# A change to a kernel

A Trainium2 kernel in raw Bass. Each change is traced through the code before it is run; then its result is given, and at the end why.

## The inputs

The reference program's inputs, by name, type and shape:

~~~text
x: float32 [3125, 16]
src: int32 [103125]
dst: int32 [103125]
edge_attr_16: float32 [103125, 16]
edge_attr_6: float32 [103125, 6]
edge_type_8: int32 [103125]
L0_gnn_W1: float32 [16, 48]
L0_gnn_b1: float32 [48]
L0_gnn_W2: float32 [48, 32]
L0_gnn_b2: float32 [32]
L0_gnn_Wfc: float32 [32, 16]
L0_gnn_bfc: float32 [16]
L1_gnn_kW1: float32 [6, 128]
L1_gnn_kb1: float32 [128]
L1_gnn_kW2: float32 [128, 128]
L1_gnn_kb2: float32 [128]
L1_gnn_kW3: float32 [128, 256]
L1_gnn_kb3: float32 [256]
L1_gnn_root_W: float32 [4, 16, 16]
L1_gnn_root_b: float32 [4, 16]
L2_gnn_W1: float32 [8, 16, 32]
L2_gnn_root1: float32 [16, 32]
L2_gnn_b1: float32 [32]
L2_gnn_W2: float32 [8, 32, 16]
L2_gnn_root2: float32 [32, 16]
L2_gnn_b2: float32 [16]
L3_gnn_W_msg: float32 [16, 256]
L3_gnn_b_msg: float32 [256]
L3_gnn_W_attn: float32 [16, 256]
L3_gnn_b_attn: float32 [256]
~~~

## The kernel

This version passes the check below. Parts that the changes do not touch are left out, as marked.

~~~python
from contextlib import ExitStack
import concourse.bass as bass
from concourse import mybir
F32 = mybir.dt.float32
F16 = mybir.dt.float16
BF16 = mybir.dt.bfloat16
I32 = mybir.dt.int32
ALU = mybir.AluOpType
ACT = mybir.ActivationFunctionType
AX_X = mybir.AxisListType.X
P = 128
N, E, LAT = 3125, 103125, 16
NP, NT = 125, 25
COLS = -(-E // P)
CH = 26
NCH = COLS // CH
# ... lines 17 to 24 left out
J3 = 13
N3 = COLS // J3
CC = 256
STAGES = [("gcn1", 16, "plain"), ("gcn2", 32, "plain")] + [(f"nnconv{i}", 16, "mlp") for i in range(DEPTH)] \
    + [("rgcn1", 32, "weighted"), ("rgcn2", 16, "weighted")]
NEAR, FAR = 5, 5
BLOCK = NEAR * P
PICK = {"gcn1": (10, 2), "gcn2": (12, 4)}
PICK.update({f"nnconv{i}": (8, 2) for i in range(DEPTH)})
MAXPICK = max(m for m, _ in PICK.values())
assert BLOCK * FAR >= N
assert NP * NT == N and NCH * CH == COLS and N3 * J3 == COLS and NCH % 2 == 1
# ... lines 37 to 45 left out
def over_chunks3(eng, body):
    body(0, 0)
    body(1, 1)
    with eng.Fori(1, N3 // 2 - 1) as turn:
        body(turn * 2, 0)
        body(turn * 2 + 1, 1)
    body(N3 - 2, 0)
    body(N3 - 1, 1)
# ... lines 54 to 65 left out
def known(k):
    return isinstance(k, int)
def half(k):
    return k // 2
def build(nc, x, src, srcT, dst, ends, etype, eaT, efT, W1, b1, W2, b2, Wfc, bfc, kW1, kb1, kW2, kb2, kW3, kb3,
          rootW, rootb, RW1, Rroot1, Rb1, RW2, Rroot2, Rb2, Wm, bm, Wa, ba, out, upto=9):
    with ExitStack() as ctx:
        def sb(name, shape, dt=F32):
            return ctx.enter_context(nc.sbuf_tensor(name, shape, dt))
        def sem(name):
            return ctx.enter_context(nc.semaphore(name))
        def dram(name, shape, dt=F32):
            return nc.dram_tensor(name, shape, dt, kind="Internal").ap()
        table16 = dram("table16", [N, 16])
        table32 = dram("table32", [N, 32])
        rel32 = dram("rel32", [N * REL, 32])
        rel16 = dram("rel16", [N * REL, 16])
        sums16 = dram("sums16", [P * COLS, 16])
        sums32 = dram("sums32", [P * COLS, 32])
        dst_rows = dram("dst_rows", [P, COLS])
        end_index = dram("end_index", [P, COLS], I32)
        neg_flags = dram("neg_flags", [P, COLS])
        attn_table = dram("attn_table", [N, 3 * CC])
        pick_index = dram("pick_index", [COLS * P], F16)
        h2_dram = dram("h2_dram", [KD, COLS * P])
        rel_index = dram("rel_index", [P, COLS], I32)
        tables = [table16, table32] + [table16] * DEPTH + [rel32, rel16]
# ... lines 93 to 99 stand in the diff
        deg = sb("deg", [NP, NT])
        dinv = sb("dinv", [NP, NT])
        inv_deg = sb("inv_deg", [NP, NT])
        X = sb("X", [NP, NT, 16])
        nodes = sb("nodes", [NP, NT, 16])
        pace = sb("pace", [1, 2])
        chain = sb("chain", [P, P])
        fix_index = sb("fix_index", [P, 1], I32)
        end_of = sb("end_of", [P, 2, J3], I32)
        W1s = sb("W1s", [16, 48]); W2s = sb("W2s", [48, 32]); Wfcs = sb("Wfcs", [32, 16])
        b1s = sb("b1s", [NP, 48]); b2s = sb("b2s", [NP, 32]); bfcs = sb("bfcs", [NP, 16])
        kW1s = sb("kW1s", [6, KD]); kW2s = sb("kW2s", [KD, KD]); kW3s = sb("kW3s", [KD, CC])
        kb1s = sb("kb1s", [KD, 1]); kb2s = sb("kb2s", [KD, 1])
        kb3s = sb("kb3s", [1, CC]); kb3p = sb("kb3p", [1, 3, CC], BF16); kb3r = sb("kb3r", [1, 2, CC])
        kb3w = sb("kb3w", [3, 2, CC], BF16)
        ones3 = sb("ones3", [3, P], BF16)
        rootWs = sb("rootWs", [16, DEPTH, 16]); rootbs = sb("rootbs", [NP, DEPTH, 16])
        RW1s = sb("RW1s", [16, REL, 32]); Rroot1s = sb("Rroot1s", [16, 32]); Rb1s = sb("Rb1s", [NP, 32])
        RW2s = sb("RW2s", [32, REL, 16]); Rroot2s = sb("Rroot2s", [32, 16]); Rb2s = sb("Rb2s", [NP, 16])
        index = sb("index", [P, 2, CH], I32)
        ARENA = 40700
# ... lines 121 to 127 stand in the diff
            for d in shape:
                n *= d
            full = n
            if dt in (BF16, F16):
# ... lines 132 to 138 stand in the diff
            if len(shape) == 2:
                v = v.rearrange("p (a b) -> p a b", a=shape[0])
            if len(shape) == 3:
                v = v.rearrange("p (a b c) -> p a b c", a=shape[0], b=shape[1])
            return v
        rows = [[carve(P, CH, 32) for _ in range(2)] for _ in range(1)][0]
        scan_in = carve(P, 32, CH + 1)
        scan_flag = carve(P, 32, CH + 1)
        scan_out = carve(P, 32, CH + 1)
        scanned_rows = [carve(P, CH, 32) for _ in range(2)]
        h1s = [carve(KD, 2 * P) for _ in range(H_RING)]
        shared = at[0]
        ysb = carve(NP, NT, CC)
        at[0] = shared
        h2s = [carve(KD, CH * P) for _ in range(2)]
        hot = [carve(P, NEAR, MAXPICK * P, dt=BF16) for _ in range(2)]
        table_f = carve(P, FAR * NEAR, 32)
        table_r = carve(P, FAR * NEAR, 32)
        table_p = [carve(P, FAR * NEAR, 32, dt=BF16) for _ in range(3)]
        pick_in = [carve(P, MAXPICK * P, dt=F16) for _ in range(2)]
        kept = [carve(P, 480) for _ in range(2)]
        feat = carve(NP, NT, 48)
        shared = at[0]
        prod = [carve(P, 2, CC) for _ in range(2)]
        agg = carve(NP, NT, 32)
        tmp = carve(NP, NT, 48)
        featT = carve(48, N)
        far_off = [carve(P, MAXPICK * P, dt=BF16) for _ in range(2)]
        rest_ = at[0]
        at[0] = shared
        eaTs = [carve(6, CH * P) for _ in range(2)]
        at[0] = rest_
        stat = sb("stat", [NP, 4, NT]); stat3 = sb("stat3", [1, 1])
        at[0] = 0
# ... lines 173 to 177 left out
        relf = [carve(P, COLS) for _ in range(REL)]
        relsum = [carve(P, COLS) for _ in range(REL)]
# ... lines 180 to 186 left out
        iota_n = carve(P, N + 1, dt=I32)
        node_row = carve(P, N + 1)
        edge_rows = [carve(NP, COLS) for _ in range(2)]
        hits = carve(NP, COLS); hits_n = carve(P, N + 1)
        small = carve(P, 64)
        firstrow_i = carve(P, P, dt=I32); lastrow_i = carve(P, P, dt=I32)
        firstrow = carve(P, P); lastrow = carve(P, P)
        iota_c = carve(P, P, dt=I32); colno = carve(P, P)
        intake = carve(P, P); intake2 = carve(P, P)
        nexti = carve(P, 1, dt=I32)
        part_i = carve(P, 1, dt=I32)
        want_i = carve(NP, NT + 1, dt=I32); want = carve(NP, NT + 1)
        rowno_f = carve(NP, NT + 1); rowno = carve(NP, NT + 1, dt=I32)
        lower = carve(NP, NT + 1)
        lastf = carve(P, 2, REL)
        inout = carve(P, 2, REL)
        nodeq = carve(NP, NT); nodeq2 = carve(NP, NT); nodeq3 = carve(NP, NT)
# ... lines 204 to 213 stand in the diff
        efTs = [carve(17, J3 * P) for _ in range(2)]
        zeros = carve(NP, 3 * CC)
        neg_in = [carve(P, J3) for _ in range(2)]
        Wcat = carve(17, 2, CC)
        at[0] = 0
        lastT = carve(P, 3, 2 * P)
        chainT = carve(P, 2 * P); peakT = carve(P, 2 * P); decT = carve(P, 2 * P); riseT = carve(P, 2 * P)
        denT = carve(P, 2 * P); numT = carve(P, 2 * P)
        shiftT = carve(P, 3, 2 * (P + 1))
        cin = carve(P, 3, CC); own = carve(P, 3 * CC); both = carve(P, 3 * CC)
        ea_ = carve(P, CC); eb_ = carve(P, CC)
        assert at[0] <= 2 * CC * (J3 + 1)
        at[0] = AFTER_PEAK
        node_att = carve(NP, NT, 2 * CC)
        nohas = carve(NP, NT)
        at[0] = 2 * CC * (J3 + 1) * 2
        summed = carve(NP, NT, 16); summed2 = carve(NP, NT, 16)
        colfirst, collast, nextfirst, spanval, partno, ones1, spaneq, spanneg = (small[:, i:i + 1] for i in range(8))
        ps = ctx.enter_context(nc.psum_tensor("ps", [P, 8, 512], F32))
# ... lines 233 to 238 left out
        paced = sem("paced")
# ... lines 240 to 263 left out
        hot_made = sem("hot_made"); picked = sem("picked"); masked = sem("masked"); kept_rows = sem("kept_rows")
        h2_stored = [sem(f"h2_stored{s}") for s in range(2)]; h2_loaded = [sem(f"h2_loaded{s}") for s in range(2)]
        pre_dma = sem("pre_dma"); pre_gather = [sem("pre_gather0"), sem("pre_gather1")]
        nexti_cleared = sem("nexti_cleared"); kb3_split = sem("kb3_split"); dstf_made = sem("dstf_made")
        relidx_made = sem("relidx_made"); rowno_made = sem("rowno_made"); below_made = sem("below_made")
        ends_counted = sem("ends_counted")
        pre_pe = sem("pre_pe"); pre_pe2 = sem("pre_pe2"); pre_pool = sem("pre_pool")
        out_done = sem("out_done")
        L3_loaded = [sem(f"L3_loaded{s}") for s in range(2)]
        end_loaded = [sem(f"end_loaded{s}") for s in range(2)]
        zeroed = sem("zeroed"); zeros_made = sem("zeros_made"); Wcat_loaded = sem("Wcat_loaded")
        x_gathered = [sem(f"x_gathered{s}") for s in range(2)]
# ... lines 276 to 283 stand in the diff
        tail_gather = sem("tail_gather"); tail_scatter = sem("tail_scatter"); tail_ready = sem("tail_ready")
        shift_made = sem("shift_made"); own_cleared = sem("own_cleared"); fixed = sem("fixed")
        endidx_made = sem("endidx_made"); negf_made = sem("negf_made")
        DENSE = [(16, [(W1s[:, :], 48, 2)]), (48, [(W2s[:, :], 32, 2)]), (32, [(Wfcs[:, :], 16, 2)])] \
            + [(16, [(rootWs[:, i, :], 16, 7)]) for i in range(DEPTH)] \
            + [(16, [(Rroot1s[:, :], 32, 4)]), (32, [(Rroot2s[:, :], 16, 4)])]
        REL_W = {7: (RW1s[:, :, :].rearrange("p r c -> p (r c)"), 256), 8: (RW2s[:, :, :].rearrange("p r c -> p (r c)"), 128)}
        GROUP = 4
        NG = -(-NT // GROUP)
        def dense_out(bank, width, t):
            per = 512 // width
            return ps[0:NP, bank + t // per, (t % per) * width:(t % per + 1) * width]
        def dense_all(bank, width):
            per = 512 // width
            for t0 in range(0, NT, per):
                n = min(per, NT - t0)
                yield t0, n, ps[0:NP, bank + t0 // per, 0:n * width].rearrange("p (t c) -> p t c", c=width)
# ... lines 301 to 334 left out
        def _(sp):
            for to, frm in LOADS:
                sp.dma_start(to, frm).then_inc(loaded, 16)
# ... lines 338 to 354 left out
            for st, (name, C, kind) in enumerate(STAGES[:upto]):
                sums = sums16 if C == 16 else sums32
                sums_v = sums.rearrange("(p k u) c -> p k (u c)", k=NCH, u=CH)
# ... lines 358 to 370 left out
                m, _ = PICK.get(name, (0, 0))
                D = CH - m
                if m:
                    sp.wait_ge(table_written, 16 * (st + 1))
                    full = N // P
# ... lines 376 to 378 left out
                    sp.dma_start(tf[0:N - full * P, full, :], tables[st][full * P:N, :]).then_inc(table_back, 16)
# ... lines 380 to 387 left out
                def body(k, s):
                    if not isinstance(k, int) or k >= 2:
                        sp.wait_ge(gathered[s], half(k) * (16 * D) + gb[s])
                    elif st:
                        sp.wait_ge(gathered[s], gb[s])
                    sp.dma_start(index[:, s, :], idx_v[:, k, :]).then_inc(index_loaded[s], 16)
                    more = m and (not known(k) or k + 1 < NCH)
                    if more and (not known(k) or st or k >= 1):
                        sp.wait_ge(hot_made, k * NEAR + NEAR * NCH * st)
                    if st == 0 and (not known(k) or k >= 2):
                        sp.wait_ge(h1_ready, k * PAIRS - PAIRS)
                    if kind == "mlp":
                        if not known(k) or k >= 2:
# ... lines 401 to 428 left out
            for half_, (w, b) in enumerate(((Wa, ba), (Wm, bm))):
                sp.dma_start(Wcat[0:16, half_, :], w).then_inc(Wcat_loaded, 16)
                sp.dma_start(Wcat[16:17, half_, :], b.rearrange("(a n) -> a n", a=1)).then_inc(Wcat_loaded, 16)
            sp.wait_ge(zeros_made, 1)
            for t in range(NT):
                sp.dma_start(attn_table[t * NP:(t + 1) * NP, :], zeros).then_inc(zeroed, 16)
            src3 = src.rearrange("p (k u) -> p k u", u=J3)
            end3 = end_index.rearrange("p (k u) -> p k u", u=J3)
            neg3 = neg_flags.rearrange("p (k u) -> p k u", u=J3)
            ef3 = efT.rearrange("c (k n) -> c k n", k=N3)
            def load_end(k, s):
                if not known(k) or k >= 2:
                    sp.wait_ge(scattered, k * (16 * J3) - 16 * J3)
                sp.dma_start(end_of[:, s, :], end3[:, k, :]).then_inc(end_loaded[s], 16)
            def load3(k, s):
# ... lines 444 to 452 stand in the diff
                sp.dma_start(efTs[s], ef3[:, k, :]).then_inc(L3_loaded[s], 16)
                if not known(k) or k >= 1:
                    load_end(k - 1, 1 - s)
            over_chunks3(sp, load3)
            load_end(N3 - 1, 1)
            sp.wait_ge(tail_scatter, 16)
            sp.dma_start(node_att, attn_table.rearrange("(p t) c -> p t c", t=NT)[:, :, CC:3 * CC]).then_inc(tail_dma, 16)
            sp.wait_ge(out_done, 1)
            sp.dma_start(out.rearrange("(p t) c -> p t c", t=NT), X[:, :, :]).then_inc(tail_dma, 16)
            sp.wait_ge(tail_dma, 32)
        @block.gpsimd
        def _(pool):
            nc.gpsimd.iota(iota_n, [[1, N + 1]], base=0, channel_multiplier=0).then_inc(pre_pool, 1)
# ... lines 466 to 478 left out
            for st, (name, C, kind) in enumerate(STAGES[:upto]):
                ib = [16 * (HALF + 1) * st, 16 * HALF * st]
                pool.wait_ge(table_written, 16 * (st + 1))
                def body(k, s):
                    pool.wait_ge(index_loaded[s], half(k) * 16 + (ib[s] + 16))
# ... lines 484 to 489 left out
                    if not isinstance(k, int):
                        pool.wait_ge(paced, k + (1 + (NCH - 5) * st - 2))
                        nc.gpsimd.tensor_tensor(pace[0:1, 0:1], pace[0:1, 1:2], pace[0:1, 1:2], ALU.add).then_inc(paced, 1)
                    for u in range(CH - PICK.get(name, (0, 0))[0]):
                        r = rows[s].rearrange("p a b -> p (a b)")
                        nc.gpsimd.indirect_dma_start(r[:, u * C:(u + 1) * C], None, tables[st],
                                                     bass.IndirectOffsetOnAxis(index[:, s, u:u + 1], 0))\
# ... lines 497 to 502 left out
                    pool.wait_ge(h1_ready, NCH * PAIRS)
                for t in range(NT):
                    nc.gpsimd.indirect_dma_start(aggf[:, t * C:(t + 1) * C], None, sums16 if C == 16 else sums32,
                                                 bass.IndirectOffsetOnAxis(last_edge[:, t:t + 1], 0)).then_inc(agg_gathered, 16)
            pool.wait_ge(table_written, 16 * 9)
            paced0 = 1 + (NCH - 5) * len(STAGES)
            def gather3(k, s):
                for u in range(J3):
                    nc.gpsimd.indirect_dma_start(xrows[s][:, u * 16:(u + 1) * 16], None, table16,
                                                 bass.IndirectOffsetOnAxis(index[:, s, u:u + 1], 0)).then_inc(x_gathered[s], 16)
            def scatter3(s):
                for u in range(J3):
                    nc.gpsimd.indirect_dma_start(attn_table, bass.IndirectOffsetOnAxis(end_of[:, s, u:u + 1], 0),
# ... lines 516 to 543 stand in the diff
            scatter3(1)
            pool.wait_ge(scattered, 16 * J3 * N3)
            pool.wait_ge(own_cleared, 1)
            nc.gpsimd.indirect_dma_start(own, None, attn_table, bass.IndirectOffsetOnAxis(fix_index[:, :], 0),
                                         bounds_check=N - 1, oob_is_err=False).then_inc(tail_gather, 16)
            pool.wait_ge(fixed, 1)
            nc.gpsimd.indirect_dma_start(attn_table, bass.IndirectOffsetOnAxis(fix_index[:, :], 0), both, None,
                                         bounds_check=N - 1, oob_is_err=False).then_inc(tail_scatter, 16)
        @block.scalar
        def _(act):
            def dense_copies(d):
                cin = DENSE[d][0]
                for g in range(NG):
# ... lines 557 to 560 left out
                    nc.scalar.activation(featT[0:cin, g * GROUP * NP:g * GROUP * NP + n], ps[0:cin, g % 2, 0:n],
# ... lines 562 to 566 left out
            def hots(st, k, s):
# ... lines 568 to 570 left out
                act.wait_ge(pick_loaded[s], half(k) * 16 + (16 * ((HALF + 1) if s == 0 else HALF) * st + 16))
                act.wait_ge(picked, (k * groups + (gb_ - groups)) if not known(k) or k >= 2 else gb_)
                for near in range(NEAR + 1):
                    if near < NEAR:
                        act.wait_ge(hot_made, k * NEAR + (NEAR * NCH * st + max(near - 1, 0)))
                        nc.scalar.activation(far_off[near % 2][:, 0:m * P], pick_in[s][:, 0:m * P], ACT.Abs,
                                             bias=neg_lanes[:, near:near + 1]).then_inc(off_made, 1)
                    if near:
                        act.wait_ge(off_made, k * NEAR + (NEAR * NCH * (st - 2) + near))
                        nc.scalar.activation(hot[s][:, near - 1, 0:m * P], far_off[(near - 1) % 2][:, 0:m * P], ACT.Relu,
                                             bias=1.0, scale=-1.0).then_inc(hot_made, 1)
            def make_h1(q, s, i):
# ... lines 583 to 585 left out
                if not known(q) or q >= b:
                    act.wait_ge(h2_ready, q + (1 - b))
                nc.scalar.activation(h1s[slot], ps[:, H1_BANKS[slot], 0:2 * P], ACT.Gelu_apprx_tanh, bias=kb1s[:, 0:1])\
                    .then_inc(h1_made, 1)
            def make_h2(q, s, i):
                act.wait_ge(h2_ready, q + 1)
                slot, place = ring(H_RING, s, i), (i % PAIRS) * 2 * P
                nc.scalar.activation(h2s[s if i >= 0 else 1 - s][:, place:place + 2 * P], ps[:, H2_BANKS[slot], 0:2 * P],
                                     ACT.Gelu_apprx_tanh, bias=kb2s[:, 0:1]).then_inc(h2_made, 1)
# ... lines 595 to 597 left out
            def mlp(k, s):
                for i in range(PAIRS):
                    q = k * PAIRS + i
                    make_h1(q, s, i)
                    if not (known(k) and q < 2):
                        make_h2(k * PAIRS + (i - 2), s, i - 2)
                    if i == 1 and (not known(k) or k >= 1):
                        store_h2(k - 1, 1 - s)
                    if i == 1 and (not known(k) or k >= 2):
                        act.wait_ge(h2_stored[s], half(k) * 16)
# ... lines 608 to 615 left out
            for d in range(DEPTH):
# ... lines 617 to 620 left out
                def chunk(k, s):
                    if not known(k) or k + 2 < NCH:
# ... lines 623 to 626 left out
                    act.wait_ge(stored[s], half(k) * 16 + 16 * ((HALF + 1) if s == 0 else HALF) * st)
                    nc.scalar.activation(o, so[:, :, 1:CH + 1].rearrange("p c u -> p u c"), ACT.Copy).then_inc(rows_scanned, 1)
                act.wait_ge(lanes_made, 1)
                hots(st, 0, 0)
                hots(st, 1, 1)
                over_chunks(act, chunk)
                act.wait_ge(to_gelu, d + 1)
                nc.scalar.activation(nodes[:, :, :], tmp[:, :, 0:16], ACT.Gelu_apprx_tanh).then_inc(gelu_done, 1)
            sqrt(3)
            for n, d in enumerate((7, 8)):
                if upto <= 6 + n:
                    return
                dense_copies(d)
                w = REL_W[d][1]
                for t in range(NT):
                    act.wait_ge(y_ready, NT * n + t + 1)
# ... lines 643 to 674 stand in the diff
            nc.scalar.activation(decT, decT, ACT.Exp).then_inc(tail_act, 1)
            act.wait_ge(tail_dve, 3)
            nc.scalar.activation(ea_, ea_, ACT.Exp).then_inc(tail_act, 1)
            act.wait_ge(tail_dve, 4)
            nc.scalar.activation(eb_, eb_, ACT.Exp).then_inc(tail_act, 1)
            sqrt(5)
        @block.tensor
        def _(pe):
            pe.wait_ge(loaded, 16 * len(LOADS))
            pe.wait_ge(pre_pool, 5)
            pe.wait_ge(below_made, 1)
            for t in range(NT + 1):
                m = nc.tensor.matmul(ps[0:NP, 6, t:t + 1], hits_n[:, t:t + NT * (NP - 1) + 1:NT], ones1, start=True, stop=True)
            m.then_inc(pre_pe, 1)
            pe.wait_ge(ends_counted, 1)
            nc.tensor.matmul(ps[:, 7, 0:REL], intake, lastf[:, 0, :], start=True, stop=True)
            nc.tensor.matmul(ps[:, 7, REL:2 * REL], intake2, lastf[:, 1, :], start=True, stop=True).then_inc(pre_pe, 1)
            def dense(d):
# ... lines 693 to 695 left out
                for g in range(NG):
                    if NG * d + g >= 2:
                        pe.wait_ge(featT_ready, NG * d + g - 1)
                    for j in range(min(GROUP, NT - g * GROUP)):
                        m = nc.tensor.transpose(ps[0:cin, g % 2, j * NP:(j + 1) * NP],
# ... lines 701 to 708 left out
                if d in REL_W:
                    n = d - 7
                    W, width = REL_W[d]
                    for t in range(NT):
                        if NT * n + t >= 2:
                            pe.wait_ge(y_taken, NT * n + t - 1)
                        nc.tensor.matmul(ps[0:NP, 2 + t % 2, 0:width], featT[0:cin, t * NP:(t + 1) * NP], W,
                                         start=True, stop=True).then_inc(y_ready, 1)
            def picks(st, k, s):
# ... lines 718 to 720 left out
                def tile(g, per, bank, t):
                    def go():
                        if g == 0 and t == 0:
                            pe.wait_ge(hot_made, k * NEAR + (NEAR * NCH * st + NEAR))
                        if t == 0:
                            before = groups_before(st) + g + 1 - groups
                            if not known(k) or k * groups + before > 0:
                                pe.wait_ge(masked, k * groups + before)
                        to = ps[:, bank, t * FAR * C:(t + 1) * FAR * C]
                        c = g * per + t
                        for near in range(NEAR):
                            for q in range(3):
                                part = table_p[q].rearrange("p a b -> p (a b)")[:, 0:FAR * NEAR * C]\
                                    .rearrange("p (n x) -> p n x", n=NEAR)
                                mm = nc.tensor.matmul(to, hot[s][:, near, c * P:(c + 1) * P], part[:, near, :],
# ... lines 736 to 747 left out
            def span_sums(st, C):
                pe.wait_ge(rows_scanned, NCH * (st + 1))
                last = scanned_rows[0].rearrange("p a b -> p (a b)")[:, (CH - 1) * C:CH * C]
                for t in range(NT):
                    m = nc.tensor.matmul(dense_out(span_bank(C), C, t), spans[:, t:t + NT * (NP - 1) + 1:NT], last,
                                         start=True, stop=True)
                m.then_inc(spans_summed, 1)
            for st, (name, C, kind) in enumerate(STAGES[:upto]):
                if kind == "mlp":
# ... lines 757 to 759 left out
                    def third(q, b, s, i):
                        before = ago(W_RING, s, i)
                        if not known(q) or q0 + q >= before:
                            pe.wait_ge(prod_done, q + (q0 + 1 - before))
                        nc.tensor.matmul(ps[:, b, :], ones3[:, :], kb3w[:, :, :].rearrange("p a b -> p (a b)"),
                                         start=True, stop=False, skip_group_check=True)
                        for j in range(2):
                            m = nc.tensor.matmul(ps[:, b, j * CC:(j + 1) * CC], h2s[s][:, (2 * i + j) * P:(2 * i + j + 1) * P], kW3s[:, :],
# ... lines 768 to 770 left out
                    def body(k, s):
                        lb = [16 * (HALF + 1) * d, 16 * HALF * d]
                        pe.wait_ge(h2_loaded[s], half(k) * 16 + (lb[s] + 16))
                        tiles = picks(st, k + 1, 1 - s) if not known(k) or k + 1 < NCH else []
# ... lines 775 to 779 left out
                if st == 0:
                    start_picks(st)
                    def first(q, s, i):
                        b = ago(H_RING, s, i)
                        if not known(q) or q >= b:
                            pe.wait_ge(h1_made, q + (1 - b))
                        nc.tensor.matmul(ps[:, H1_BANKS[ring(H_RING, s, i)], 0:2 * P], kW1s[:, :],
                                         eaTs[s][:, i * 2 * P:(i + 1) * 2 * P], start=True, stop=True).then_inc(h1_ready, 1)
                    def second(q, s, i):
                        slot, b = ring(H_RING, s, i), ago(H_RING, s, i)
                        pe.wait_ge(h1_made, q + 1)
                        if not known(q) or q >= b:
                            pe.wait_ge(h2_made, q + (1 - b))
                        nc.tensor.matmul(ps[:, H2_BANKS[slot], 0:2 * P], kW2s[:, :], h1s[slot], start=True, stop=True)\
                            .then_inc(h2_ready, 1)
                    def body0(k, s):
                        pe.wait_ge(ea_loaded[s], half(k) * 16 + 16)
                        tiles = picks(0, k + 1, 1 - s) if not known(k) or k + 1 < NCH else []
                        for i in range(PAIRS):
# ... lines 799 to 802 left out
                            if not (known(k) and q < 2):
# ... lines 804 to 807 left out
                if st == 1:
                    start_picks(st)
                    def body1(k, s):
                        if not known(k) or k + 1 < NCH:
                            for tile in picks(1, k + 1, 1 - s):
                                tile()
                    over_chunks(pe, body1)
                if kind == "weighted":
                    dense(st + 1)
                span_sums(st, C)
                if st == 0:
                    dense(0)
                    dense(1)
                if st == 1:
# ... lines 822 to 832 stand in the diff
                                     Wcat.rearrange("p a b -> p (a b)"), start=True, stop=True).then_inc(wa_ready, 1)
            over_chunks3(pe, body3)
            pe.wait_ge(num_done, N3)
            pe.wait_ge(scored, N3 * J3)
# ... lines 837 to 843 stand in the diff
                    m = nc.tensor.transpose(ps[:, 1 + q, h * P:(h + 1) * P], st_, ident[:, :])
            m.then_inc(tail_pe, 1)
            pe.wait_ge(shift_made, 1)
            for q in range(3):
                for h in range(2):
                    m = nc.tensor.transpose(ps[:, 3 + q, h * P:(h + 1) * P], shiftT[:, q, h * (P + 1):h * (P + 1) + P], ident[:, :])
            m.then_inc(tail_pe, 1)
        @block.vector
        def _(dve):
            v = nc.vector
            n_made = [0]
            def step(ins):
                ins.then_inc(made, 1)
                n_made[0] += 1
                dve.wait_ge(made, n_made[0])
            v.memset(nexti, -1).then_inc(nexti_cleared, 1)
            v.memset(pace[:, :], 0.0).then_inc(paced, 1)
# ... lines 861 to 864 left out
            step(v.tensor_tensor(kb3r[:, 0, :], kb3s[:, :], kb3p[:, 0, :], ALU.subtract))
            step(v.tensor_copy(kb3p[:, 1, :], kb3r[:, 0, :]))
            step(v.tensor_tensor(kb3r[:, 1, :], kb3r[:, 0, :], kb3p[:, 1, :], ALU.subtract))
# ... lines 868 to 893 left out
            step(v.tensor_copy(rowno_f, ps[0:NP, 6, 0:NT + 1]))
# ... lines 895 to 903 left out
            step(v.tensor_tensor(deg[:, :], lower[:, 1:NT + 1], lower[:, 0:NT], ALU.subtract))
# ... lines 905 to 919 left out
            step(v.tensor_scalar(spans[:, :], node_row[:, 0:N], spanneg, None, ALU.is_equal))
# ... lines 921 to 964 left out
            step(v.tensor_copy(inout.rearrange("p a b -> p (a b)"), ps[:, 7, 0:2 * REL]))
# ... lines 966 to 985 left out
            def layernorm(y, square=None):
                sq = tmp[:, :, 32:48] if square is None else square
                step(v.tensor_reduce(stat[:, 0, :], y, AX_X, ALU.add))
                step(v.tensor_scalar(stat[:, 0, :], stat[:, 0, :], 1.0 / 16, None, ALU.mult))
                step(v.tensor_tensor(y, y, over_t(stat[:, 0, :], 16), ALU.subtract))
# ... lines 991 to 1004 left out
            def add_dense(d, y, bank, width, other=None):
                dve.wait_ge(dense_done, d + 1)
                for t0, n, piece in dense_all(bank, width):
                    step(v.tensor_tensor(y[:, t0:t0 + n, :], (y if other is None else other)[:, t0:t0 + n, :], piece, ALU.add))
            def edge_sums(st, C, kind):
# ... lines 1010 to 1020 left out
                def make_hot(k, s):
                    if kind == "mlp":
                        return
                    dve.wait_ge(pick_loaded[s], half(k) * 16 + (16 * ((HALF + 1) if s == 0 else HALF) * st + 16))
                    if not known(k) or k >= 2 or st:
                        dve.wait_ge(picked, k * groups + (groups_before(st) - (groups if (not known(k) or k >= 2) else k * groups)))
# ... lines 1027 to 1029 left out
                def keep(k, s):
# ... lines 1031 to 1033 left out
                    for g, c0, per, bank in pick_groups(st):
                        dve.wait_ge(picked, k * groups + (gb_ + g + 1))
                        kk = kept[g % 2][:, 0:per * FAR * C]
                        if not known(k) or k * groups + gb_ + g >= 2:
                            dve.wait_ge(kept_rows, k * groups + (gb_ + g - 1))
                        v.tensor_tensor(kk.rearrange("p (u f c) -> p u f c", u=per, f=FAR),
                                        ps[:, bank, 0:per * FAR * C].rearrange("p (u f c) -> p u f c", u=per, f=FAR),
# ... lines 1041 to 1045 left out
                if m:
# ... lines 1047 to 1060 left out
                    def rest(q, frm):
                        for near in range(NEAR):
                            step(v.tensor_tensor(tr[:, near], frm[:, near], tp[q][:, near], ALU.subtract))
# ... lines 1064 to 1072 left out
                def body(k, s):
# ... lines 1074 to 1080 left out
                    if kind == "mlp":
                        dve.wait_ge(gathered[s], half(k) * (16 * D) + (gb[s] + 16 * D))
                        if m:
                            dve.wait_ge(kept_rows, k * groups + (groups_before(st) + groups))
                        for i in range(PAIRS + 1):
                            b = (PAIRS * s + i) % 2
                            if i < PAIRS:
# ... lines 1088 to 1091 left out
                                v.tensor_tensor(prod[b].rearrange("p t (i o) -> p t i o", i=16),
                                                ps[:, W_BANKS[ring(W_RING, s, i)], :].rearrange("p (t i o) -> p t i o", t=2, i=16),
# ... lines 1094 to 1102 left out
                    else:
                        dve.wait_ge(gathered[s], half(k) * (16 * D) + (gb[s] + 16 * D))
                        if m:
                            dve.wait_ge(kept_rows, k * groups + (groups_before(st) + groups))
                        to = sin3[:, :, 1:CH + 1].rearrange("p c u -> p u c")
                        if kind == "weighted":
                            w = weight[:, :].rearrange("p (k u) -> p k u", u=CH)[:, k, :]
                            v.tensor_tensor(to, r, w.unsqueeze(2).broadcast_to([P, CH, C]), ALU.mult).then_inc(rows_taken, 1)
                        else:
                            v.tensor_copy(to, r).then_inc(rows_taken, 1)
# ... lines 1113 to 1123 left out
                    if not isinstance(k, int) or k >= 2 or st:
                        dve.wait_ge(stored[s], half(k) * 16 + sb0)
                    v.tensor_copy(o, sout3[:, :, 1:CH + 1].rearrange("p c u -> p u c")).then_inc(rows_scanned, 1)
                def chunk(k, s):
                    if m and (not known(k) or k + 2 < NCH):
                        make_hot(k + 2, s)
                    body(k, s)
                    if m and (not known(k) or k + 1 < NCH):
# ... lines 1132 to 1168 left out
            for d in range(DEPTH):
# ... lines 1170 to 1181 left out
                v.tensor_tensor(tmp[:, :, 0:16], a, ps[0:NP, 7, 0:NT * 16].rearrange("p (t c) -> p t c", c=16),
# ... lines 1183 to 1191 left out
                edge_sums(6, 32, "weighted")
                a = finish_sums(6, 32)
                step(v.tensor_tensor(a, a, over_c(Rb1s[:, :], NT, 32), ALU.add))
                add_dense(7, a, 4, 32)
                dve.wait_ge(table_written, 16 * 7)
                step(v.tensor_scalar(feat[:, :, 0:32], a, 0.0, None, ALU.max))
                v.memset(stat[:, 1, :], 0.0).then_inc(table_ready, 1)
                v.memset(stat[:, 2, :], 0.0).then_inc(feat_ready, 1)
            if upto > 7:
                edge_sums(7, 16, "weighted")
                a = finish_sums(7, 16)
                step(v.tensor_tensor(a, a, over_c(Rb2s[:, :], NT, 16), ALU.add))
                add_dense(8, a, 4, 16)
# ... lines 1205 to 1216 stand in the diff
            step(v.memset(zeros, 0.0))
            v.memset(stat[:, 0, :], 0.0).then_inc(zeros_made, 1)
            v.memset(stat[:, 1, :], 0.0).then_inc(tail_ready, 1)
            v.memset(stat[:, 2, :], 0.0).then_inc(table_ready, 1)
            def score(k, s):
                dve.wait_ge(x_gathered[s], half(k) * (16 * J3) + 16 * J3)
                if not known(k) or k >= 2:
                    dve.wait_ge(rows_made, k * 3 - 3)
                for u in range(J3):
# ... lines 1226 to 1250 stand in the diff
                dve.wait_ge(decay_exp, k + 1)
                v.tensor_tensor_scan(scores[s][:, 0, :], decay, scores[s][:, 0, :], 0.0, ALU.mult, ALU.add).then_inc(den_done, 1)
                v.tensor_tensor_scan(scores[s][:, 1, :], decay, scores[s][:, 1, :], 0.0, ALU.mult, ALU.add).then_inc(num_done, 1)
                dve.wait_ge(den_done, k + 1)
# ... lines 1255 to 1260 stand in the diff
                step(v.tensor_copy(lastT[:, q, :], ps[:, q, 0:2 * P]))
            step(v.tensor_copy(chainT.rearrange("p (a b) -> p a b", a=2), chain[:, :].unsqueeze(1).broadcast_to([P, 2, P])))
            step(v.tensor_tensor_scan(peakT, chainT, lastT[:, 0, :], 0.0, ALU.add, ALU.max))
            v.tensor_tensor(riseT, lastT[:, 0, :], peakT, ALU.subtract).then_inc(tail_dve, 1)
            step(v.memset(decT, -BIG))
            cT, kT, xT = (a.rearrange("p (a b) -> p a b", a=2) for a in (chainT, peakT, decT))
            step(v.tensor_tensor(xT[:, :, 1:P], cT[:, :, 1:P], kT[:, :, 0:P - 1], ALU.add))
            v.tensor_tensor(xT[:, :, 1:P], xT[:, :, 1:P], kT[:, :, 1:P], ALU.subtract).then_inc(tail_dve, 1)
            dve.wait_ge(tail_act, 2)
            step(v.tensor_tensor(denT, lastT[:, 1, :], riseT, ALU.mult))
            step(v.tensor_tensor(numT, lastT[:, 2, :], riseT, ALU.mult))
            step(v.tensor_tensor_scan(lastT[:, 1, :], decT, denT, 0.0, ALU.mult, ALU.add))
            step(v.tensor_tensor_scan(lastT[:, 2, :], decT, numT, 0.0, ALU.mult, ALU.add))
            step(v.memset(shiftT, 0.0))
            for q, a in enumerate((peakT, lastT[:, 1, :], lastT[:, 2, :])):
# ... lines 1276 to 1281 left out
            for q in range(3):
                step(v.tensor_copy(cin[:, q, :], ps[:, 3 + q, 0:2 * P]))
            step(v.tensor_tensor(both[:, 0:CC], own[:, 0:CC], cin[:, 0, :], ALU.max))
            v.tensor_tensor(ea_, own[:, 0:CC], both[:, 0:CC], ALU.subtract).then_inc(tail_dve, 1)
            v.tensor_tensor(eb_, cin[:, 0, :], both[:, 0:CC], ALU.subtract).then_inc(tail_dve, 1)
            dve.wait_ge(tail_act, 4)
            for q in (1, 2):
                o_ = own[:, q * CC:(q + 1) * CC]
                step(v.tensor_tensor(o_, o_, ea_, ALU.mult))
                step(v.tensor_tensor(cin[:, q, :], cin[:, q, :], eb_, ALU.mult))
                step(v.tensor_tensor(both[:, q * CC:(q + 1) * CC], o_, cin[:, q, :], ALU.add))
# ... lines 1293 to 1295 left out
            den, num = node_att[:, :, 0:CC], node_att[:, :, CC:2 * CC]
            step(v.tensor_tensor(den, den, over_t(nohas, CC), ALU.add))
# ... lines 1298 to 1307 left out
def kernel(**inputs):
# ... lines 1309 to 1316 left out
    a["src"], a["dst"], a["edge_type_8"] = edges(a["src"], 0), edges(a["dst"], N), edges(a["edge_type_8"], 0)
# ... lines 1318 to 1328 left out
    out = nc.dram_tensor("out_0", (N, LAT), F32, kind="ExternalOutput").ap()
# ... lines 1330 to 1332 left out
~~~

## The check

Each version is built for the chip and then run in the instruction-level simulator with its race detector on. The run must end, and the outputs must be finite and agree with the reference within bounds. A version can fail by a data race, a semaphore race, a deadlock, NaN or inf, wrong values, a read of memory that it has not written, or a refusal by the build. The simulator fills memory that was never written with NaN and refuses most reads of bytes that still belong to an earlier tile. The race detector takes semaphore waits and drains, with what follows from them, as order. Queue order serves between TensorE's matmuls and transposes, except in the row-tile case below; on another engine it does not order a compute instruction's write after an earlier compute instruction's read, whatever the distance. It also counts as data races, when nothing orders them, two engines on one PSUM bank and 32-partition quadrant, reads included; two matmuls from different row tiles of one tiling mode into one bank and quadrant; and two Pool instructions in which different Q7 cores both read or both write the same 16 partitions, the cores being counted from each operand's start partition. A wait on an engine's compute instruction covers its earlier compute instructions. Most reads of SBUF or PSUM bytes last written under another tensor's name are refused, padding included.

## Change 1, to the kernel above

~~~diff
--- before.py
+++ after.py
@@ -93,7 +93,6 @@
         indices = [src] * (2 + DEPTH) + [rel_index] * 2
         notstart = sb("notstart", [P, COLS])
         weight = sb("weight", [P, COLS])
-        spans = sb("spans", [P, N])
         ident = sb("ident", [P, P])
         last_edge = sb("last_edge", [NP, NT], I32)
         has = sb("has", [NP, NT])
@@ -121,7 +120,9 @@
         pick_mask = sb("pick_mask", [P, COLS, FAR], BF16)
         neg_lanes = sb("neg_lanes", [P, NEAR])
         lanes = sb("lanes", [P, NEAR])
-        arena = sb("arena", [P, ARENA])
+        arena = sb("arena", [P, ARENA + N])
+        spans = arena[:, ARENA:ARENA + N]
+        limit = [ARENA]
         at = [0]
         def carve(parts, *shape, dt=F32):
             n = 1
@@ -132,7 +133,7 @@
                 n = (n + 1) // 2
             v = arena[0:parts, at[0]:at[0] + n]
             at[0] += n
-            assert at[0] <= ARENA, at[0]
+            assert at[0] <= limit[0], at[0]
             if dt != F32:
                 v = v.bitcast(dt)
                 v = v[:, 0:full]
@@ -204,10 +205,11 @@
         endf = carve(P, COLS); endi = carve(P, COLS, dt=I32); negf = carve(P, COLS)
         prevlast_row = carve(P, P); wholerow = carve(P, P)
         at[0] = 0
+        limit[0] = ARENA + N
         scores = [carve(P, 2, CC * (J3 + 1)) for _ in range(2)]
         decay = carve(P, CC * (J3 + 1))
         attn_neg = carve(P, CC * (J3 + 1))
-        peak = carve(P, CC * (J3 + 1))
+        peak = [carve(P, CC * (J3 + 1)) for _ in range(2)]
         AFTER_PEAK = at[0]
         end_rows = carve(P, J3, 3 * CC)
         xrows = [carve(P, J3 * 16) for _ in range(2)]
@@ -276,8 +278,9 @@
         scattered = sem("scattered")
         wa_ready = sem("wa_ready"); scored = sem("scored")
         neg_made = sem("neg_made"); peaked = sem("peaked"); carries = sem("carries")
-        risen = sem("risen"); risen_exp = sem("risen_exp")
-        decay_begun = sem("decay_begun"); decayed = sem("decayed"); decay_exp = sem("decay_exp")
+        found = sem("found"); risen = sem("risen"); clipped = sem("clipped")
+        risen_exp = sem("risen_exp"); decay_exp = sem("decay_exp")
+        index3_loaded = [sem(f"index3_loaded{s}") for s in range(2)]
         weighted_msg = sem("weighted_msg"); den_done = sem("den_done"); num_done = sem("num_done")
         rows_made = sem("rows_made")
         tail_pe = sem("tail_pe"); tail_dve = sem("tail_dve"); tail_act = sem("tail_act"); tail_dma = sem("tail_dma")
@@ -444,9 +447,9 @@
                 before = not known(k) or k >= 2
                 if before:
                     sp.wait_ge(x_gathered[s], half(k) * (16 * J3))
-                sp.dma_start(index[:, s, 0:J3], src3[:, k, :]).then_inc(L3_loaded[s], 16)
+                sp.dma_start(index[:, s, 0:J3], src3[:, k, :]).then_inc(index3_loaded[s], 16)
                 if before:
-                    sp.wait_ge(neg_made, k - 1)
+                    sp.wait_ge(found, k * J3 - J3)
                 sp.dma_start(neg_in[s], neg3[:, k, :]).then_inc(L3_loaded[s], 16)
                 if before:
                     sp.wait_ge(wa_ready, k * J3 - J3)
@@ -516,28 +519,24 @@
                                                  end_rows[:, u, :], None, bounds_check=N - 1, oob_is_err=False)\
                         .then_inc(scattered, 16)
             for k in range(2):
-                pool.wait_ge(L3_loaded[k], 48)
+                pool.wait_ge(index3_loaded[k], 16)
                 gather3(k, k)
             pool.wait_ge(zeroed, 16 * NT)
             def body3(k, s):
-                pool.wait_ge(peaked, k + 1)
-                if not known(k) or k >= 1:
-                    pool.wait_ge(num_done, k)
-                d3, n3, p3 = (a.rearrange("p (c u) -> p c u", u=J3 + 1) for a in (decay, attn_neg, peak))
-                nc.gpsimd.tensor_tensor(d3[:, :, 1:J3 + 1], p3[:, :, 0:J3], n3[:, :, 1:J3 + 1], ALU.add).then_inc(decay_begun, 1)
+                if not known(k) or k + 2 < N3:
+                    pool.wait_ge(scored, k * J3 + J3)
+                    pool.wait_ge(index3_loaded[s], half(k) * 16 + 32)
+                    if not known(k):
+                        pool.wait_ge(paced, k * 2 + (paced0 - 4))
+                        nc.gpsimd.tensor_tensor(pace[0:1, 0:1], pace[0:1, 1:2], pace[0:1, 1:2], ALU.add).then_inc(paced, 1)
+                    gather3(k + 2, s)
                 if not known(k) or k >= 1:
                     pool.wait_ge(end_loaded[1 - s], half(k + 1) * 16)
                     pool.wait_ge(rows_made, k * 3)
-                if not known(k) or k + 2 < N3:
-                    pool.wait_ge(scored, k * J3 + J3)
-                    pool.wait_ge(L3_loaded[s], half(k) * 48 + 96)
-                if not known(k):
-                    pool.wait_ge(paced, k + (paced0 - 2))
-                    nc.gpsimd.tensor_tensor(pace[0:1, 0:1], pace[0:1, 1:2], pace[0:1, 1:2], ALU.add).then_inc(paced, 1)
-                if not known(k) or k >= 1:
+                    if not known(k):
+                        pool.wait_ge(paced, k * 2 + (paced0 - 3))
+                        nc.gpsimd.tensor_tensor(pace[0:1, 0:1], pace[0:1, 1:2], pace[0:1, 1:2], ALU.add).then_inc(paced, 1)
                     scatter3(1 - s)
-                if not known(k) or k + 2 < N3:
-                    gather3(k + 2, s)
             over_chunks3(pool, body3)
             pool.wait_ge(end_loaded[1], 16 * (N3 // 2))
             pool.wait_ge(rows_made, 3 * N3)
@@ -643,32 +642,42 @@
                     nc.scalar.activation(ysb[:, t, 0:w], ps[0:NP, 2 + t % 2, 0:w], ACT.Copy).then_inc(y_taken, 1)
             sqrt(4)
             n3 = attn_neg.rearrange("p (c u) -> p c u", u=J3 + 1)
-            p3 = peak.rearrange("p (c u) -> p c u", u=J3 + 1)
+            p3 = [a.rearrange("p (c u) -> p c u", u=J3 + 1) for a in peak]
             d3 = decay.rearrange("p (c u) -> p c u", u=J3 + 1)
+            e3 = [scores[s][:, 0, :].rearrange("p (c u) -> p c u", u=J3 + 1) for s in range(2)]
+            t3 = [scores[s][:, 1, :].rearrange("p (c u) -> p c u", u=J3 + 1) for s in range(2)]
             def make_neg(k, s):
-                act.wait_ge(L3_loaded[s], half(k) * 48 + 48)
+                act.wait_ge(L3_loaded[s], half(k) * 32 + 32)
                 nc.scalar.activation(n3[:, :, 1:J3 + 1], neg_in[s].unsqueeze(1).broadcast_to([P, CC, J3]), ACT.Copy)\
                     .then_inc(neg_made, 1)
-            def body3(k, s):
-                e3 = scores[s][:, 0, :].rearrange("p (c u) -> p c u", u=J3 + 1)
-                t3 = scores[s][:, 1, :].rearrange("p (c u) -> p c u", u=J3 + 1)
-                act.wait_ge(risen, k + 1)
-                nc.scalar.activation(e3[:, :, 1:J3 + 1], e3[:, :, 1:J3 + 1], ACT.Exp).then_inc(risen_exp, 1)
-                if not known(k) or k + 1 < N3:
-                    act.wait_ge(decay_begun, k + 1)
-                    make_neg(k + 1, 1 - s)
-                act.wait_ge(decayed, k + 1)
-                nc.scalar.activation(d3[:, :, 1:J3 + 1], d3[:, :, 1:J3 + 1], ACT.Exp).then_inc(decay_exp, 1)
-                if not known(k) or k >= 1:
-                    act.wait_ge(scattered, k * (16 * J3))
-                for n, (a, ready, count) in enumerate(((p3, None, 0), (e3, den_done, 1), (t3, num_done, 1))):
-                    if ready is not None:
-                        act.wait_ge(ready, k + 1)
+            def rows_out(k, s):
+                for n, (a, ready) in enumerate(((p3[s], peaked), (e3[s], den_done), (t3[s], num_done))):
+                    act.wait_ge(ready, k + 1)
+                    if n == 0 and (not known(k) or k >= 1):
+                        act.wait_ge(scattered, k * (16 * J3))
                     nc.scalar.activation(end_rows[:, :, n * CC:(n + 1) * CC],
                                          a[:, :, 1:J3 + 1].rearrange("p c u -> p u c"), ACT.Copy).then_inc(rows_made, 1)
+            def body3(k, s):
+                act.wait_ge(peaked, k + 1)
+                act.wait_ge(neg_made, k + 1)
+                for u in range(J3):
+                    nc.scalar.activation(n3[:, :, u + 1:u + 2], p3[s][:, :, u:u + 1], ACT.Identity,
+                                         bias=neg_in[s][:, u:u + 1]).then_inc(found, 1)
+                if not known(k) or k >= 1:
+                    rows_out(k - 1, 1 - s)
+                act.wait_ge(risen, k + 1)
+                nc.scalar.activation(d3[:, :, 1:J3 + 1], e3[s][:, :, 1:J3 + 1], ACT.Relu).then_inc(clipped, 1)
+                act.wait_ge(clipped, k * 2 + 1)
+                nc.scalar.activation(e3[s][:, :, 1:J3 + 1], e3[s][:, :, 1:J3 + 1], ACT.Relu, scale=-1.0).then_inc(clipped, 1)
+                if not known(k) or k + 1 < N3:
+                    make_neg(k + 1, 1 - s)
+                act.wait_ge(clipped, k * 2 + 2)
+                nc.scalar.activation(e3[s][:, :, 1:J3 + 1], e3[s][:, :, 1:J3 + 1], ACT.Exp, scale=-1.0).then_inc(risen_exp, 1)
+                nc.scalar.activation(d3[:, :, 1:J3 + 1], d3[:, :, 1:J3 + 1], ACT.Exp, scale=-1.0).then_inc(decay_exp, 1)
             act.wait_ge(zeros_made, 1)
             make_neg(0, 0)
             over_chunks3(act, body3)
+            rows_out(N3 - 1, 1)
             act.wait_ge(tail_dve, 1)
             nc.scalar.activation(riseT, riseT, ACT.Exp).then_inc(tail_act, 1)
             act.wait_ge(tail_dve, 2)
@@ -822,11 +831,11 @@
                     dense(2)
             pe.wait_ge(Wcat_loaded, 64)
             pe.wait_ge(tail_ready, 1)
-            RING = 7
+            RING = 8
             def body3(k, s):
-                pe.wait_ge(L3_loaded[s], half(k) * 48 + 48)
+                pe.wait_ge(L3_loaded[s], half(k) * 32 + 32)
                 for u in range(J3):
-                    back_ = RING if u >= RING else (RING - 1 if u < J3 - RING else J3)
+                    back_ = RING if u >= RING else (J3 - RING if u < J3 - RING else J3)
                     if not known(k) or k * J3 + u - back_ >= 0:
                         pe.wait_ge(scored, k * J3 + (u - back_ + 1))
                     nc.tensor.matmul(ps[:, u % RING, :], efTs[s][:, u * P:(u + 1) * P],
@@ -837,7 +846,7 @@
             u = J3 + 1
             pe.wait_ge(peaked, N3)
             for h in range(2):
-                pk = peak.rearrange("p (c u) -> p c u", u=u)[:, h * P:(h + 1) * P, J3]
+                pk = peak[1].rearrange("p (c u) -> p c u", u=u)[:, h * P:(h + 1) * P, J3]
                 nc.tensor.transpose(ps[:, 0, h * P:(h + 1) * P], pk, ident[:, :])
                 for q in range(2):
                     st_ = scores[1][:, q, :].rearrange("p (c u) -> p c u", u=u)[:, h * P:(h + 1) * P, J3]
@@ -1205,12 +1214,13 @@
                 step(v.tensor_tensor(tmp[:, :, 0:16], a, X[:, :, :], ALU.add))
                 layernorm(tmp[:, :, 0:16])
             U = J3 + 1
-            n3, p3, d3 = (a.rearrange("p (c u) -> p c u", u=U) for a in (attn_neg, peak, decay))
+            n3, d3 = (a.rearrange("p (c u) -> p c u", u=U) for a in (attn_neg, decay))
+            p3 = [a.rearrange("p (c u) -> p c u", u=U) for a in peak]
             e3 = [scores[s][:, 0, :].rearrange("p (c u) -> p c u", u=U) for s in range(2)]
             t3 = [scores[s][:, 1, :].rearrange("p (c u) -> p c u", u=U) for s in range(2)]
             step(v.memset(n3[:, :, 0:1], -BIG))
             step(v.memset(d3[:, :, 0:1], 0.0))
-            step(v.memset(p3[:, :, J3:U], 0.0))
+            step(v.memset(p3[1][:, :, J3:U], 0.0))
             step(v.memset(e3[1][:, :, J3:U], 0.0))
             step(v.memset(t3[1][:, :, J3:U], 0.0))
             step(v.tensor_copy(nodes[:, :, :], X[:, :, :]))
@@ -1226,25 +1236,25 @@
                     dve.wait_ge(wa_ready, k * J3 + (u + 1))
                     to = scores[s].rearrange("p a (i o u) -> p a i o u", i=16, o=16)[:, :, :, :, u + 1]
                     x_ = xrows[s][:, u * 16:(u + 1) * 16].unsqueeze(1).unsqueeze(3).broadcast_to([P, 2, 16, 16])
-                    v.tensor_tensor(to, ps[:, u % 7, :].rearrange("p (a i o) -> p a i o", a=2, i=16), x_,
+                    v.tensor_tensor(to, ps[:, u % 8, :].rearrange("p (a i o) -> p a i o", a=2, i=16), x_,
                                     ALU.mult).then_inc(scored, 1)
             def attend(k, s):
-                v.tensor_copy(e3[s][:, :, 0:1], p3[:, :, J3:U]).then_inc(carries, 1)
-                v.tensor_copy(t3[s][:, :, 0:1], t3[1 - s][:, :, J3:U]).then_inc(carries, 1)
-                dve.wait_ge(carries, k * 3 + 2)
+                v.tensor_copy(e3[s][:, :, 0:1], p3[1 - s][:, :, J3:U]).then_inc(carries, 1)
+                dve.wait_ge(carries, k * 3 + 1)
                 dve.wait_ge(scored, k * J3 + J3)
                 dve.wait_ge(neg_made, k + 1)
+                v.tensor_tensor_scan(peak[s], attn_neg, scores[s][:, 0, :], 0.0, ALU.add, ALU.max).then_inc(peaked, 1)
                 if not known(k) or k >= 1:
-                    dve.wait_ge(rows_made, k * 3 - 2)
-                v.tensor_tensor_scan(peak, attn_neg, scores[s][:, 0, :], 0.0, ALU.add, ALU.max).then_inc(peaked, 1)
+                    sums(k - 1, 1 - s)
                 dve.wait_ge(peaked, k + 1)
                 v.tensor_copy(e3[s][:, :, 0:1], e3[1 - s][:, :, J3:U]).then_inc(carries, 1)
-                v.tensor_tensor(e3[s][:, :, 1:U], e3[s][:, :, 1:U], p3[:, :, 1:U], ALU.subtract).then_inc(risen, 1)
+                v.tensor_copy(t3[s][:, :, 0:1], t3[1 - s][:, :, J3:U]).then_inc(carries, 1)
+                dve.wait_ge(found, k * J3 + J3)
+                v.tensor_tensor(e3[s][:, :, 1:U], e3[s][:, :, 1:U], n3[:, :, 1:U], ALU.subtract).then_inc(risen, 1)
                 dve.wait_ge(carries, k * 3 + 3)
                 if not known(k) or k + 1 < N3:
                     score(k + 1, 1 - s)
-                dve.wait_ge(decay_begun, k + 1)
-                v.tensor_tensor(d3[:, :, 1:U], d3[:, :, 1:U], p3[:, :, 1:U], ALU.subtract).then_inc(decayed, 1)
+            def sums(k, s):
                 dve.wait_ge(risen_exp, k + 1)
                 v.tensor_tensor(t3[s][:, :, 1:U], t3[s][:, :, 1:U], e3[s][:, :, 1:U], ALU.mult).then_inc(weighted_msg, 1)
                 dve.wait_ge(weighted_msg, k + 1)
@@ -1255,6 +1265,7 @@
                 dve.wait_ge(num_done, k + 1)
             score(0, 0)
             over_chunks3(dve, attend)
+            sums(N3 - 1, 1)
             dve.wait_ge(rows_made, 3 * N3)
             dve.wait_ge(tail_pe, 1)
             for q in range(3):
~~~

### Trace

1. The diff, in order.
- `spans` stops being its own tensor and becomes the last N columns of `arena`. `limit` replaces the ARENA bound in `carve`, and is raised for the attention layout.
- `peak` becomes two buffers.
- Semaphores `decay_begun` and `decayed` go; `found`, `clipped` and `index3_loaded[2]` come.
- SP counts the index load apart, and the neg load waits on `found`.
- Pool loses the decay add, gathers before it scatters, and makes two pace steps per chunk in the loop.
- ACT builds `found`, two Relus and two Exps, and delays `rows_out` by one chunk.
- PE's RING goes 7 to 8 (bank `u % 8`) and reads `peak[1]`.
- DVE delays `sums` by one chunk and subtracts `n3`.

2. Space. COLS=806, J3=13, N3=62. In floats: scores 14336, decay 17920, attn_neg 21504, peak 28672 (AFTER_PEAK), end_rows 38656, xrows 39072, efTs 42400, zeros 43168, neg_in 43194, Wcat 43706. The limit is 43825. `node_att` ends at 41472 and `nohas` at 41497. In bytes, 162800 + 12500 became 175300, so nothing grows. The tail scratch sums to 5894, within 7168.

3. Are `spans` bytes (from 40700) overwritten before PE's last read in `span_sums(7)`? `zeros`, `efTs`, `neg_in` and Wcat land there. The zeros memset follows `finish_sums(7, 16)`, which consumes the span bank; its wait is left out, but the result depends on it. efTs and neg_in are issued after `sp.wait_ge(zeros_made, 1)`.

4. Wcat is loaded before that wait, and it formerly sat at 39610, outside `spans`. What orders it now? Pool waits `table_written, 16 * 9`. The ninth table write is absent from every printed stretch that follows: SP from Wcat on is fully printed, and so are ACT from `sqrt(4)` and Pool. It therefore stands in SP's omitted lines before Wcat, and it copies data that DVE releases with the final `table_ready`, after `nodes` is written and after zeros. Its exact wait is left out, but the passing code needs one there for the table to be right. Wcat follows it in SP's order, so PE's span reads are over.

5. Loads. `L3_loaded[s]` gains 32 per chunk (neg, ef). ACT and PE wait `half(k) * 32 + 32`: k=0 gives 32, k=61 gives 992 = 31*32. Can neg of k+2 fill in for ef of k? Neg of k=2 waits `found` 13, which follows `peaked` 1 and `neg_made` 1, and `make_neg(0)` had seen all 32. Closed. For the index, gather of k+2 waits `half(k) * 16 + 32`: k=0 gives 32, the second load of slot 0; k=59 gives 496. The index reload waits for the gather that read it.

6. Pace. The loop runs k=2..59, and paced0=209. At k=2 the waits are 209 and 210; at k=3, 211 and 212. Each is the count the previous pace step leaves. All touch partition 0 only. No constant beyond this loop uses `paced`.

7. Pool buffers. Gather k+2 into `xrows[s]` waits `scored` 13k+13, so chunk k's readers are done. Scatter k-1 waits `rows_made` 3k and `end_loaded[1-s]` at half(k+1)*16: k=1 gives 16 on slot 0, k=2 gives 16 on slot 1. `end_rows` is rewritten by `rows_out(k-1)` only after `scattered` (k-1)*208, so chunks up to k-2 are out. The epilogue `rows_out(61)` waits 61*208, which Pool's body 61 supplies.

8. `attn_neg` now has two writers. `make_neg(k)` fills it; DVE's scan reads it; ACT waits `peaked` k+1 and `neg_made` k+1, then 13 Identity writes replace columns 1..13; DVE waits `found` 13k+13, subtracts, and raises `risen`; ACT waits `risen` k+1 before `make_neg(k+1)`. Every reuse has a wait. The bias `neg_in[s][:, u:u+1]` is a [P,1] operand in SBUF, and SP reloads it after `found` for that chunk, which also covers the older `make_neg` read.

9. `peak[s]`. The scan of chunk k overwrites what ACT read for k-2. `score(k)`, run in the attend before, waits `rows_made` 3k-3, covering `rows_out(k-2)` and the earlier Identity reads. DVE's own carry read of that buffer was closed by `carries` 3(k-1)+1. Chunk 0 takes its carry from `p3[1]` column J3, memset by a `step`. The memset and later peak bytes overlie old stage buffers such as `feat`, whose PE reads end before `dense_done` 9.

10. `scores` and `decay`. Carries: one copy, wait 3k+1, two copies, wait 3k+3; the total matches. The second e3 carry reads `e3[1-s]` column J3, which `sums(k-1)` just finished, ending on both done waits. `score(k+1, 1-s)` waits `rows_made` 3k and `carries` 3k+3 before overwriting. ACT's Relu writes decay after `rows_out(k-1)` has waited `den_done` and `num_done` at k, so both scans have read it. In-place `e3`: `clipped` 2k+1 orders the second Relu after the first's read; 2k+2 orders both Exps. DVE uses them after `risen_exp` and the printed `decay_exp` wait.

11. Values. Let x = e - (previous peak + neg). If x > 0 the peak is e: decay should be exp(-x) and the weight 1; exp(-relu(x)) and exp(-relu(-x)) give those. If x < 0 decay is 1 and the weight exp(x), again matching. With neg = -BIG, relu gives about BIG and the Exp of its negative is 0. `p3[..., 0]` holds the carried peak since `n3[..., 0]` is -BIG, so u=0 is right. Column 0 of d3 stays 0.

12. PE ring of 8 over 13 columns. u=8..12 goes back 8. u=0..4 shares a bank with u+8 of the previous chunk, distance 5 = J3 - RING. u=5..7 shares with itself, distance 13. For k=1, u=0 the wait is 13-5+1 = 9, covering item 8 in bank 0. No bank is written while DVE reads it. Bank 7's first use follows `tail_ready`, after DVE's dense reads. The tail transposes wait `num_done` 62 and `scored` 806, and chunk 61 has s=1, so `peak[1]` and `scores[1]` are right.

13. Is there a cycle? At a middle trip k, DVE scans peak k, then `sums(k-1)` needs ACT's Exps, which need only `risen` k and `rows_out(k-2)`. That needs scatter k-3 in Pool body k-2, preceded by gather k, which needs index k. SP issues index k after load3(k-1), whose last wait is scatter up to k-4. Then `score(k+1)` needs `rows_out(k-1)`, issued by ACT after `found` k and before it waits `risen` k+1. That needs scatter k-2 in Pool body k-1, behind gather k+1, whose index waits in SP behind scatter up to k-3. All dependencies point backwards. At the end, `sums(61)`, `rows_out(61)`, `load_end(61)` (needs scatters 0..59) and `scatter3(1)` unwind in turn.

14. Weighing. No fault is found. The riskiest access is the Wcat load over the old `spans` bytes, closed by the ninth table write that must precede it on SP, though its line is omitted. Next is the double use of `attn_neg`, closed by `act.wait_ge(risen, k + 1)`. Two more semaphores leave little doubt. The forecast is a pass.

Verdict before the run: it passes the check (chance of passing: 87 in 100).

### Result

The version passed the check.

## Why change 1 passed

A near version failed with a data race:

~~~text
PsumBankConflict: PSUM bank conflict (core 0): PE WRITE(ps) and the earlier DVE READ(ps) both use PSUM bank 0, partitions 0-31, and nothing orders them: the earlier instruction is DVE instruction #5879 and engine PE is only synchronized with DVE instructions through #5877.
Prior Instruction I-22799 : DVE TensorTensor wait:S[wa_ready]>=9 out=[dt.float32@arena_set+9:[[43825, 128], [14, 512]]] in=[dt.float32@ps_set:[[4096, 128], [1, 512]], dt.float32@arena_set+38784:[[43825, 128], [0, 2], [1, 16], [0, 16]]] op=AluOpType.mult  update:S[scored]++1
[cut]
~~~

From that version to this one:

~~~diff
--- before.py
+++ after.py
@@ -836,5 +836,5 @@
                 pe.wait_ge(L3_loaded[s], half(k) * 32 + 32)
                 for u in range(J3):
-                    back_ = RING if u >= RING else (RING - 1 if u < J3 - RING else J3)
+                    back_ = RING if u >= RING else (J3 - RING if u < J3 - RING else J3)
                     if not known(k) or k * J3 + u - back_ >= 0:
                         pe.wait_ge(scored, k * J3 + (u - back_ + 1))
~~~

The easiest place to break is the PSUM ring. RING goes from 7 to 8 while a chunk still has J3 = 13 matmuls. At u < 5, bank `u % RING` was last used by item u+8 of the previous chunk, 13-8 = 5 items back. `J3 - RING` is exactly that distance. At k = 1, u = 0 PE waits `scored` 13-5+1 = 9, which covers item 8, the last reader of bank 0.

The near version kept `RING - 1`, so it went back 7 and waited only for 7. Its message fits. DVE instruction #5879 reads bank 0, waits `wa_ready` >= 9 and writes at arena+9, which is u = 8 of chunk 0. PE was synchronized only through #5877, two instructions short, as 7 is to 9. The PE instruction's own number is not printed; k = 1, u = 0 is likely. With RING = 7 the old expression was right by coincidence, since both `RING - 1` and 13-7 are 6.

The deciding rule is in the check and in the Trainium skill's PSUM page: two engines on one bank and quadrant need an order, reads included.

The other new reuses have their own waits: `attn_neg` by `act.wait_ge(risen, k + 1)`, `peak[s]` by `rows_made` before the next `score`.

The trace in hindsight. The forecast was right. Step 12 decides it: distance 5, wait 9 and item 8 in bank 0 all recount, and the near run confirms that this wait is needed. The final step ranked the Wcat load as riskiest instead.

Step 13 is false where it says the Exps "need only `risen` k and `rows_out(k-2)`". In the same body `make_neg` for chunk k stands before them and waits `L3_loaded` for that chunk. SP's neg and ef loads for it wait `found` and `wa_ready` 13k-13, both raised for chunk k-2, so no cycle follows.

Steps 3, 4 and the end of step 9 rested on left-out lines: the span-bank wait, the ninth table write and the old stage reads. The pass settles those doubts for the simulator; the chip was not run.

To carry over. When a PSUM ring's length changes and does not divide the items per chunk, recompute for each index at the chunk's start how far back its bank was last used, and compare that with the wait. An expression that fitted the old length may have done so by coincidence.
